# A change to a kernel

A Trainium2 kernel in raw Bass. Each change is traced through the code before it is run; then its result is given, and at the end why.

## The inputs

From the reference program:

~~~python
kernel_name = 'mk_gnn_preln_d2_gnn_r64_57b8d2'
~~~

The reference program's inputs, by name, type and shape:

~~~text
x: float32 [100000, 64]
src: int32 [25000]
dst: int32 [25000]
edge_attr_32: float32 [25000, 32]
L0_gnn_W_conv: float32 [64, 64]
L0_gnn_b_conv: float32 [64]
L0_gnn_W_res: float32 [64, 64]
L0_gnn_b_res: float32 [64]
L0_gnn_gamma: float32 [64]
L0_gnn_beta: float32 [64]
L1_gnn_W_m1: float32 [160, 80]
L1_gnn_b_m1: float32 [80]
L1_gnn_W_m2: float32 [80, 64]
L1_gnn_b_m2: float32 [64]
L1_gnn_W_c1: float32 [128, 96]
L1_gnn_b_c1: float32 [96]
L1_gnn_W_c2: float32 [96, 64]
L1_gnn_b_c2: float32 [64]
~~~

## The kernel

This version passes the check below. Parts that the changes do not touch are left out, as marked.

~~~python
from contextlib import ExitStack
import concourse.bass as bass
from concourse import mybir
F32 = mybir.dt.float32
BF16 = mybir.dt.bfloat16
I32 = mybir.dt.int32
ALU = mybir.AluOpType
ACT = mybir.ActivationFunctionType
AX = mybir.AxisListType.X
P = 128
D = 64
DE = 32
# ... lines 13 to 15 left out
EC = ER * D
EG = P * EJ
R = 16
RD = R * D
K = RD // P
STEP = P * R
HALF = 512
LN_EPS = 1e-5
BN_EPS = 1e-5
SHIFT = 32.0
BEYOND = 1048576
MAGIC = float(0x5F3759DF)
ROOT = 9
XS = 6
CS = 3
RS = 4
# ... lines 32 to 37 stand in the diff
        self.sem, self.incs = sem, incs
    def after(self, step, k=None):
        return step * self.incs + (self.incs if k is None else k)
    def part(self, eng, step, k):
        if step >= 0:
            eng.wait_ge(self.sem, step * self.incs + k)
    def done(self, eng, step):
        self.part(eng, step, self.incs)
class Slots:
    def __init__(self, sems, incs=16):
        self.sems, self.incs = sems, incs
    def of(self, step):
        return self.sems[step % len(self.sems)]
    def after(self, step):
        return (step // len(self.sems) + 1) * self.incs
    def done(self, eng, step):
        if step >= 0:
            eng.wait_ge(self.of(step), self.after(step))
# ... lines 56 to 58 left out
def program(nc, t, out):
# ... lines 60 to 62 left out
    NS = N // STEP
# ... lines 64 to 67 left out
    S = NS + 1
# ... lines 69 to 71 left out
    with ExitStack() as ctx:
        def sb(name, shape, dt=F32):
            return ctx.enter_context(nc.sbuf_tensor(name, shape, dt))
        def pb(name):
            return ctx.enter_context(nc.psum_tensor(name, [P, 2 * HALF], F32))
# ... lines 77 to 80 left out
        def slots(name, n, incs=16):
            return Slots([sem(f"{name}{q}") for q in range(n)], incs)
        agg_rows = nc.dram_tensor("agg_rows", (N, D), F32).ap()
        r_rows = nc.dram_tensor("r_rows", (S, P, RD), F32).ap()
# ... lines 85 to 89 left out
        ident = sb("ident", [P, P])
# ... lines 91 to 118 left out
        xt = [sb(f"xt{q}", [P, RD]) for q in range(XS)]
# ... lines 120 to 124 left out
        cT = [sb(f"cT{b}", [H2, 2, HALF]) for b in range(2)]
# ... lines 126 to 131 left out
        h2 = [xc[1], esq_wide, xc[2], xc[0]]
        rn = rT + rb
        r_junk, zero = rb[0], rb[1]
        rsum = sb("rsum", [P, 2 * S])
        rsq = sb("rsq", [P, S])
# ... lines 137 to 172 left out
        x_ring = [sb(f"x_ring{q}", [P, EC]) for q in range(2)] + [gout[0][:, 0:EC], gout[0][:, EC:2 * EC]]
# ... lines 174 to 178 left out
        W = [pb(f"banks{i}") for i in range(4)]
        def bank(i):
            return W[i // 2][:, (i % 2) * HALF:(i % 2 + 1) * HALF]
# ... lines 182 to 194 left out
        A_x = slots("x_loaded", XS)
# ... lines 196 to 206 left out
        A_st = slots("r_stored", 2)
        G_x = slots("edge_x_gathered", RS, 16 * ER)
        X_st = slots("edge_x_stashed", RS)
        E_x = slots("edge_x_loaded", 4)
        E_sm = slots("same_next_loaded", 2)
# ... lines 212 to 226 left out
        E_st = slots("edge_r_stored", 6)
# ... lines 228 to 231 left out
        G_p = slots("agg_scattered", 4, 16 * EJ)
        G_a = slots("edge_agg_gathered", RS, 16 * EJ)
        Y_st = slots("edge_agg_stashed", RS)
        B_x = slots("x_rows_loaded", XB)
        B_r = slots("r_loaded", 4)
        B_rb = stage("r_normed")
        B_x2 = stage("x2_summed")
        B_cen = stage("x2_centered", 2)
        B_sq = stage("x2_squared")
        B_ss = stage("x2_squares_summed")
        BC_inv = stage("x2_deviations_inverted", ROOT)
        B_h = stage("h2_ready", 2)
        B_t = stage("h2_transposed", 2)
        B_ht = stage("h2T_copied", 2)
        B_c = stage("c_product", 2)
        B_cg = stage("c_gelu", 2)
        B_o = stage("out_product", 2)
        B_og = stage("out_gelu", 2)
# ... lines 250 to 256 stand in the diff
        C_ga = stage("edge_agg_added")
        C_rt = stage("edge_r_transposed")
        C_r = stage("edge_r_normed")
        C_xt = stage("edge_x_transposed")
        C_ft = stage("agg_transposed")
        C_sc = stage("filled_and_summed", 2)
        C_x = stage("edge_x2_summed", 2)
        C_cen = stage("edge_x2_centered")
        C_sq = stage("edge_x2_squared")
        C_ss = stage("edge_x2_squares_summed")
        C_h = stage("edge_h2_ready")
        C_t = stage("edge_h2_transposed")
        C_tc = stage("edge_h2T_copied")
        C_m1 = stage("message1_product")
        C_g1 = stage("message1_gelu")
        C_m2 = stage("message2_product")
# ... lines 273 to 281 left out
        C_put = slots("final_rows_scattered", 4, 16 * EJ)
        main = NS * STEP
        def dense_rows(a, s):
            if s < NS:
                return a[s * STEP:(s + 1) * STEP, :].rearrange("(p r) d -> p (r d)", r=R)
            return a[main:N, :].rearrange("(p r) d -> p (r d)", r=R)
        def nodes_of(s):
            return P if s < NS else PT
# ... lines 290 to 295 left out
        def is_step(s):
            return 0 <= s < S
        def is_half(u):
            return 0 <= u < 2 * S
        def is_group(g):
            return 0 <= g < G
        def blocks(a, p):
            return a if p == P else a.rearrange("f (k n) -> f k n", n=P)[:, :, 0:p]
        def rows(a):
            return a.rearrange("p (r d) -> p r d", d=D)
        def side(a, k):
            return a.rearrange("p (j s d) -> p j s d", s=2, d=D)[:, :, k, :]
        def per_row(a, n=D):
            return a.unsqueeze(2).broadcast_to([a.shape[0], a.shape[1], n])
        def cols(a, w):
# ... lines 311 to 316 stand in the diff
        @block.sync
        def _(sp):
            def load_x(s):
                A_ctr.done(sp, s - XS)
                p = nodes_of(s)
                sp.dma_start(xt[s % XS][0:p, :], dense_rows(x, s)).then_inc(A_x.of(s), 16)
            sp.dma_start(edge_idx[:, :, :], t["edge_idx"][:, 0:2, :]).then_inc(s_idx, 16)
            load_x(0)
            load_x(1)
            sp.dma_start(packed[:, :], t["weights"]).then_inc(s_w, 16)
            load_x(2)
            load_x(3)
            sp.dma_start(zero[:, 0:2 * G * EJ].bitcast(I32).rearrange("p (k n) -> p k n", k=2),
                         t["edge_idx"][:, 2:4, :]).then_inc(s_near, 16)
            sp.dma_start(flat[0:FP, 0:3 * FC].bitcast(I32).rearrange("p (k n) -> p k n", k=3),
# ... lines 332 to 334 left out
            def store_r(s):
                sp.wait_ge(A_relu.sem, A_relu.after(s))
                p = nodes_of(s)
# ... lines 338 to 340 left out
                sp.dma_start(o, i).then_inc(A_st.of(s), 16)
# ... lines 342 to 346 left out
            def stash_x(n0, n1):
                for n in range(n0, n1):
                    g = group_of(n)
                    p = edges_of(g)
                    sp.wait_ge(G_x.of(n), G_x.after(n))
                    sp.dma_start(edge_x[g][0:p, :], x_ring[n % RS][0:p, :]).then_inc(X_st.of(n), 16)
            stashed = 0
            for i in range(PAIRS):
                a = 2 * i
                for s in (a + XS, a + XS + 1):
                    if is_step(s):
                        load_x(s)
                for s in (a - 2, a - 1):
                    if is_step(s):
# ... lines 361 to 366 left out
            def load_edge_x(n):
                E_ctr.done(sp, n - 4)
                sp.wait_ge(X_st.of(n), X_st.after(n))
                g = group_of(n)
                p = edges_of(g)
                sp.dma_start(xe[n % 4][0:p, :], edge_x[g][0:p, :]).then_inc(E_x.of(n), 16)
            def load_same(to, a, g, k, p0, p1, loaded):
                c = edges_of(g) * EJ
                sp.dma_start(to[p0:p1, 0:c], a[g * EG:g * EG + c].unsqueeze(0).broadcast_to([p1 - p0, c]))\
                  .then_inc(loaded.of(k), 16)
# ... lines 377 to 379 left out
            def store_edge_r(n):
# ... lines 381 to 383 left out
                sp.dma_start(edge_r[g][0:p, :], rr[n % 6][0:p, :]).then_inc(E_st.of(n), 16)
            def zero_rows(s):
                p = nodes_of(s)
                sp.dma_start(dense_rows(agg_rows, s), zero[0:p, :]).then_inc(s_zero, 16)
# ... lines 388 to 390 left out
            store_r(S - 1)
            for i in range(PAIRS + 1):
# ... lines 393 to 396 left out
                for n in (a, a + 1):
# ... lines 398 to 401 left out
                    for z in (2 * n, 2 * n + 1):
                        if is_step(z):
# ... lines 404 to 406 left out
            def load_rows(s):
                if s < XS:
                    sp.wait_ge(A_ctr.sem, A_ctr.after(S - 1))
                elif s < XB:
                    sp.wait_ge(E_w.sem, E_w.after(G - 1))
                    sp.wait_ge(E_t.sem, E_t.after(G - 1))
                B_bt.done(sp, s - XB)
                p = nodes_of(s)
                sp.dma_start(blocks(x2T[s % XB][:, :], p), blocks(xT[s], p)).then_inc(B_x.of(s), 16)
            def load_r(s):
                if s == 0:
                    sp.wait_ge(A_rsq.sem, A_rsq.after(S - 1))
                    A_st.all_done(sp, S)
                    sp.wait_ge(s_zero, 16 * S)
                B_x2.done(sp, s - 4)
# ... lines 422 to 430 stand in the diff
                if g < 4:
                    E_st.all_done(sp, G)
                    sp.wait_ge(E_stat.sem, E_stat.after(G - 1))
                p = edges_of(g)
                sp.dma_start(xe[g % 4][0:p, :], edge_x[g][0:p, :]).then_inc(C_ld.of(g), 16)
                sp.dma_start(rr[g % 4][0:p, :], edge_r[g][0:p, :]).then_inc(C_ld.of(g), 16)
                sp.dma_start(ga[g % 4][0:p, :], edge_agg[g][0:p, :]).then_inc(C_ld.of(g), 16)
            def load_attr(g):
                C_m1.done(sp, g - 4)
                c = edges_of(g) * EJ
                q = (g % 4) * DE
                sp.dma_start(attr[q:q + DE, 0:c], eaT[:, g * EG:g * EG + c]).then_inc(C_ea.of(g), 16)
            def load_prev(n):
                C_sc.done(sp, n - MS)
                if n < 2:
                    sp.wait_ge(E_scan.sem, E_scan.after(G - 1))
                elif n < MS:
                    sp.wait_ge(B_x2.sem, B_x2.after(S - 3))
                load_same(mask[n % MS], prev_row, min(n, G - 1), n, 0, D, C_sm)
                load_same(mask[n % MS], prev_row, max(n - LAG, 0), n, D, P, C_sm)
            def stash_agg(g0, g1):
                for g in range(g0, g1):
                    p = edges_of(g)
                    sp.wait_ge(G_a.of(g), G_a.after(g))
                    sp.dma_start(edge_agg[g][0:p, :], agg_ring[g % RS][0:p, :]).then_inc(Y_st.of(g), 16)
            stashed = 0
            for s in range(2):
                load_rows(s)
                load_r(s)
# ... lines 460 to 484 stand in the diff
            for i in range(-1, PAIRS + 2):
                a, b = 2 * i, 2 * i + 1
                if LAG <= b + 2 < G:
                    load_attr(b + 2)
                for n in (a + 4, b + 4):
                    if MS <= n < G + LAG:
                        load_prev(n)
                for g in (a + 6, b + 6):
                    if is_group(g):
                        load_edges(g)
                if LAG <= a + 4 < G:
                    load_attr(a + 4)
                due = min(G, stashed + 3)
                stash_agg(stashed, due)
                stashed = due
            B_st.all_done(sp, S)
            C_put.all_done(sp, G)
        @block.gpsimd
        def _(pool):
            A = nc.gpsimd
            A.memset(ident[:, :], 0.0).then_inc(s_c, 1)
# ... lines 506 to 509 left out
            A.affine_select(out=ident[:, :], in_=ident[:, :], compare_op=ALU.not_equal, fill=1.0,
# ... lines 511 to 521 left out
            def gather_x(n):
# ... lines 523 to 526 left out
                for j in range(EJ):
                    for k, idx in enumerate((dst_idx, src_idx)):
                        c = (2 * j + k) * D
                        gather(x_ring[n % RS][0:p, c:c + D], x, idx_of(idx, g, j, p), G_x.of(n))
            def put_agg(n):
# ... lines 532 to 536 left out
                for j in range(EJ):
                    scatter(agg_rows, idx_of(put_first, g, j, p), agg_of(g, p)[:, j * D:(j + 1) * D], G_p.of(n))
            def gather_agg(g):
# ... lines 540 to 542 left out
                for j in range(EJ):
                    gather(agg_ring[g % RS][0:p, j * D:(j + 1) * D], agg_rows, idx_of(src_idx, g, j, p), G_a.of(g))
            def put_final(g):
# ... lines 546 to 549 left out
                for j in range(EJ):
                    scatter(out, idx_of(put_last, g, j, p), agg_of(g, p)[:, j * D:(j + 1) * D], C_put.of(g))
# ... lines 552 to 556 left out
            pool.wait_ge(s_zero, 16 * S)
# ... lines 558 to 562 left out
            B_st.all_done(pool, S)
# ... lines 564 to 566 left out
        def _(dve):
# ... lines 568 to 581 left out
            def in_stage(st, step):
                k = [0]
                def done(ins):
                    k[0] += 1
                    ins.then_inc(st.sem, 1)
                    st.part(dve, step, k[0])
# ... lines 588 to 596 left out
            def setup_weights():
# ... lines 598 to 611 left out
                V.tensor_tensor(fold[:, :], ident[:, 0:D], ident[:, D:P], ALU.add).then_inc(s_b, 1)
                V.tensor_tensor(less_mean[:, :], less_mean[:, :], ident[:, :], ALU.add).then_inc(s_m, 1)
# ... lines 614 to 630 left out
            def sum_squares(total, squares, squared, step, st):
                squared.done(dve, step)
                V.tensor_reduce(total, rows(squares), AX, ALU.add).then_inc(st.sem, 1)
# ... lines 634 to 637 left out
            def polish(k, p, c0, c1):
# ... lines 639 to 641 left out
                A_inv.part(dve, k, 1)
                V.scalar_tensor_tensor(out=a, in0=half, scalar=-4.0, in1=half, op0=ALU.mult, op1=ALU.mult)\
                 .then_inc(A_inv.sem, 1)
                A_inv.part(dve, k, 2)
                V.tensor_tensor(a, a, v, ALU.mult).then_inc(A_inv.sem, 1)
                A_inv.part(dve, k, 3)
                V.scalar_tensor_tensor(out=root, in0=a, scalar=3.0, in1=half, op0=ALU.add, op1=ALU.mult)\
                 .then_inc(A_inv.sem, 1)
                A_inv.part(dve, k, 4)
            def subtract_mean(tile, source, total, st, step, k):
                V.tensor_reduce(total, rows(source), AX, ALU.add).then_inc(st.sem, 1)
                st.part(dve, step, k)
                V.scalar_tensor_tensor(out=rows(tile), in0=per_row(total), scalar=-1.0 / D, in1=rows(source),
                                       op0=ALU.mult, op1=ALU.add).then_inc(st.sem, 1)
            def relu_scale(tile, source, deviation, st):
                V.scalar_tensor_tensor(out=tile, in0=source, scalar=0.0, in1=per_row(deviation), op0=ALU.max,
                                       op1=ALU.mult).then_inc(st.sem, 1)
            def dstat(i, s, p):
                return stat[0:p, i, (s % 2) * R:(s % 2 + 1) * R]
# ... lines 661 to 663 left out
            def center(s):
                p = nodes_of(s)
                dve.wait_ge(A_x.of(s), A_x.after(s))
                A_t.done(dve, s - 4)
                subtract_mean(xc4[s % 4][0:p, :], xt[s % XS][0:p, :], dstat(0, s, p), A_ctr, s, 1)
            center(0)
            center(1)
            for i in range(PAIRS):
                pair = [s for s in (2 * i, 2 * i + 1) if is_step(s)]
                if i == 4:
                    setup_same()
                for s in pair:
                    p = nodes_of(s)
                    sum_squares(dstat(1, s, p), sq[s % 2][0:p, :], A_sq, s, A_ss)
                if is_step(2 * i + 2):
                    center(2 * i + 2)
                polish(i, nodes_of(pair[-1]), 0, R * len(pair))
                for s in pair:
                    p = nodes_of(s)
                    t_ = rows(xc4[s % 4][0:p, :])
                    relu_scale(t_, t_, dstat(3, s, p), A_h)
                if is_step(2 * i + 3):
# ... lines 686 to 688 left out
            def edge_center(n):
                p = edges_of(group_of(n))
                dve.wait_ge(E_x.of(n), E_x.after(n))
                E_t.done(dve, n - 4)
                E_w.done(dve, n - 4)
                if n == 2:
                    A_t.done(dve, S - 1)
                subtract_mean(ec[n % 4][0:p, :], xe[n % 4][0:p, :], estat(0, n, p), E_ctr, n, 1)
            def edge_score(n):
                p = edges_of(group_of(n))
                t_ = ec[n % 4][0:p, :]
                relu_scale(rows(t_), rows(t_), estat(3, n, p), E_h)
                dve.wait_ge(E_h.sem, E_h.after(n))
                E_sc.done(dve, n - 1)
                V.tensor_tensor(rows(prod[0:p, :]), side(t_, 0), side(t_, 1), ALU.mult).then_inc(E_sc.sem, 1)
                dve.wait_ge(E_sc.sem, E_sc.after(n, 1))
                E_exp.done(dve, n - 2)
                V.tensor_reduce(score[n % 2][0:p, :], rows(prod[0:p, :]), AX, ALU.add).then_inc(E_sc.sem, 1)
# ... lines 707 to 712 left out
            def edge_scan(n):
                c = edges_of(group_of(n)) * EJ
                dve.wait_ge(E_wt.sem, E_wt.after(n))
                dve.wait_ge(E_sm.of(n), E_sm.after(n))
# ... lines 717 to 722 left out
            def edge_finish(n):
# ... lines 724 to 728 left out
                here = rows(agg_of(g, p))
# ... lines 730 to 733 left out
                V.tensor_tensor(here, acc[:, :, 0:D], per_row(i_), ALU.mult).then_inc(E_f.sem, 1)
            def edge_agg_r(n):
# ... lines 736 to 740 left out
                V.tensor_tensor(rows(ragg[n % 2][0:p, :]), rows(agg_of(g, p)), side(rr[n % 6][0:p, :], 0), ALU.mult)\
# ... lines 742 to 766 left out
            def link(ins):
                c[0] += 1
                ins.then_inc(s_bnd, 1)
                dve.wait_ge(s_bnd, c[0])
            dve.wait_ge(A_relu.sem, A_relu.after(S - 1))
            dve.wait_ge(A_rsq.sem, A_rsq.after(S - 1))
# ... lines 773 to 794 left out
            def half_of(u):
                return u // 2, nodes_of(u // 2), slice((u % 2) * HALF, (u % 2 + 1) * HALF)
            def add_r(s):
                p = nodes_of(s)
                here = blocks(x2T[s % XB][:, :], p)
                dve.wait_ge(B_x.of(s), B_x.after(s))
                dve.wait_ge(B_rb.sem, B_rb.after(s))
                V.tensor_tensor(here, here, blocks(rn[s % 4][:, :], p), ALU.add).then_inc(B_x2.sem, 1)
            def sum_x2(s):
                p = nodes_of(s)
                sum_squares(dstat(1, s, p), sq[s % 2][0:p, :], B_sq, s, B_ss)
            def invert_pair(i, midway=None):
                pair = [s for s in (2 * i, 2 * i + 1) if is_step(s)]
                if pair:
                    invert(i, nodes_of(pair[-1]), 0, R * len(pair), BC_inv, B_ss, pair[-1],
                           midway)
                elif midway:
# ... lines 812 to 819 stand in the diff
                here = blocks(x2T[s % XB][:, c], p)
                dve.wait_ge(B_og.sem, u + 1)
# ... lines 822 to 828 stand in the diff
                add_r(s)
            for s in range(2):
                sum_x2(s)
            invert_pair(0)
            for u in range(2):
                relu_half(u)
            for s in range(2, 4):
                add_r(s)
            def each(*todo):
                for do, k in todo:
                    if is_half(k):
# ... lines 840 to 858 stand in the diff
                dve.wait_ge(C_ld.of(g), C_ld.after(g))
                V.tensor_tensor(here, here, rows(ga[g % 4][0:p, :]), ALU.add).then_inc(C_ga.sem, 1)
            def scan(n):
                g = n - LAG
                low, high = is_group(n), is_group(g)
                r_ = slice(0 if low else D, P if high else D)
                c_ = EG if low and high else edges_of(n if low else g) * EJ
                if low:
                    dve.wait_ge(C_ft.sem, C_ft.after(n))
                    C_x.done(dve, n - 2)
                if high:
                    dve.wait_ge(C_g2.sem, C_g2.after(g))
                    C_c.done(dve, g - 2)
                dve.wait_ge(C_sm.of(n), C_sm.after(n))
                C_sc.done(dve, n - 1)
# ... lines 874 to 877 left out
            def sum_x2(g):
                p = edges_of(g)
                c_ = p * EJ
                here = x2e[g % 4][:, 0:c_]
                dve.wait_ge(C_r.sem, C_r.after(g))
                dve.wait_ge(C_xt.sem, C_xt.after(g))
                V.tensor_tensor(here, here, bank(1)[:, 0:c_], ALU.add).then_inc(C_x.sem, 1)
                dve.wait_ge(C_x.sem, C_x.after(g, 1))
                dve.wait_ge(C_sc.sem, C_sc.after(g, 1))
                here = x2e[g % 4][0:D, 0:c_]
                V.scalar_tensor_tensor(out=here, in0=scanned[g % 2][0:D, 0:c_], scalar=bn2[0:D, 0:1], in1=here,
                                       op0=ALU.mult, op1=ALU.add).then_inc(C_x.sem, 1)
            def edge_h2(g):
                p = edges_of(g)
                C_fin.done(dve, g - 6)
                relu_scale(rows(h2e[g % 6][0:p, :]), rows(bank(3 + g % 2)[0:p, :]), estat(3, g, p), C_h)
            def pair_sum(k):
                w, c_ = pair_shape(k)
                here = outT[k % 2][0:w, 0:c_]
                dve.wait_ge(C_og.sem, C_og.after(k))
                V.tensor_tensor(here, here, dst_x2[k % 4][0:w, 0:c_], ALU.add).then_inc(C_g.sem, 1)
            def edge_final(g):
                p = edges_of(g)
                dve.wait_ge(C_bt.sem, C_bt.after(g // 2))
                V.tensor_tensor(rows(agg_of(g, p)), side(bank(7)[0:p, :], g % 2), side(h2e[g % 6][0:p, :], 0), ALU.add)\
# ... lines 903 to 934 left out
        def _(act):
            A = nc.scalar
            act.wait_ge(s_w, 16)
            def square(s, ready, summed, st):
                p = nodes_of(s)
# ... lines 940 to 947 left out
            def copy_hT(s):
                p = nodes_of(s)
                for b in range(2):
                    c = slice(b * HALF, (b + 1) * HALF)
                    A_t.part(act, s, b + 1)
                    A_r.part(act, s - 2, b + 1)
                    A.activation(blocks(hT2[s % 2][:, c], p), blocks(W[0][:, c], p), ACT.Copy).then_inc(A_ht.sem, 1)
            def relu_r(s):
                p = nodes_of(s)
                A_st.done(act, s - 2)
                A_rsq.done(act, s - 2)
                for b in range(2):
                    c = slice(b * HALF, (b + 1) * HALF)
                    act.wait_ge(A_r.sem, A_r.after(s, b + 1))
                    A.activation(blocks(rT[s % 2][:, c], p), blocks(W[1][:, c], p), ACT.Relu, bias=bres2[:, :],
                                 accum_out=rsum[:, 2 * s + b:2 * s + b + 1]).then_inc(A_relu.sem, 1)
            def square_r(s):
                p = nodes_of(s)
# ... lines 966 to 970 left out
            for i in range(PAIRS + 1):
                a, b = 2 * i, 2 * i + 1
                if is_step(b):
                    square(b, A_ctr, A_ss, A_sq)
                if is_step(a - 2):
                    relu_r(a - 2)
                if is_step(a):
                    last = b if is_step(b) else a
                    seed_roots(i, nodes_of(last), 0, R * (last - a + 1), last)
                if is_step(a - 2):
                    square_r(a - 2)
                if is_step(a + 2):
                    square(a + 2, A_ctr, A_ss, A_sq)
                if is_step(a - 1):
                    relu_r(a - 1)
                    square_r(a - 1)
                for s in (a, b):
                    if is_step(s):
# ... lines 989 to 1037 left out
            def norm_r(s):
                p = nodes_of(s)
                here = blocks(rn[s % 4][:, :], p)
                act.wait_ge(B_r.of(s), B_r.after(s))
                A.activation(here, here, ACT.Identity, bias=bn2[:, 1:2], scale=bn2[:, 0:1]).then_inc(B_rb.sem, 1)
            def square_x2(s):
                p = nodes_of(s)
                B_cen.done(act, s)
                B_ss.done(act, s - 2)
                A.activation(sq[s % 2][0:p, :], W[s % 2][0:p, :], ACT.Square).then_inc(B_sq.sem, 1)
            def copy_h2T(u):
                p = nodes_of(u // 2)
                c = slice((u % 2) * HALF, (u % 2 + 1) * HALF)
                act.wait_ge(B_t.sem, u + 1)
                B_c.part(act, u // 2 - 1, u % 2 + 1)
                A.activation(blocks(hT[:, c], p), blocks(bank(6), p), ACT.Copy).then_inc(B_ht.sem, 1)
            def gelu_c(u):
                p = nodes_of(u // 2)
                act.wait_ge(B_c.sem, u + 1)
                B_o.part(act, u // 2 - 1, u % 2 + 1)
                to = cT[u % 2]
                A.activation(blocks(to[:, 0, :], p), blocks(bank(4)[0:H2, :], p), ACT.Gelu, bias=bc1[:, :])
                A.activation(blocks(to[:, 1, :], p), blocks(bank(5)[0:H2, :], p), ACT.Gelu, bias=bc1[:, :])\
                 .then_inc(B_cg.sem, 1)
            def gelu_out(u):
                s, p = u // 2, nodes_of(u // 2)
                c = slice((u % 2) * HALF, (u % 2 + 1) * HALF)
                act.wait_ge(B_o.sem, u + 1)
                B_g.part(act, s - 2, u % 2 + 1)
                A.activation(blocks(gout[s % 2][:, c], p), blocks(bank(7), p), ACT.Gelu, bias=bc2[:, :])\
                 .then_inc(B_og.sem, 1)
            act.wait_ge(s_bnd, BN_DONE)
            norm_r(0)
            norm_r(1)
            square_x2(0)
# ... lines 1073 to 1096 stand in the diff
                C_cen.done(act, g - 4)
                if g == 0:
                    act.wait_ge(E_stat.sem, E_stat.after(G - 1))
                    act.wait_ge(B_c.sem, B_c.after(S - 1))
                c = p * EJ
                A.activation(x2e[g % 4][:, 0:c], bank(1)[:, 0:c], ACT.Identity, bias=bn2[:, 1:2],
                             scale=bn2[:, 0:1]).then_inc(C_r.sem, 1)
            def square_edges(g):
                p = edges_of(g)
# ... lines 1106 to 1112 stand in the diff
                h = (g % 2) * D
                act.wait_ge(C_x.sem, C_x.after(g))
                C_g.done(act, g // 2 - 4)
                if g == 0:
                    act.wait_ge(B_bt.sem, B_bt.after(S - 1))
                A.activation(dst_x2[(g // 2) % 4][h:h + D, 0:p * EJ], x2e[g % 4][0:D, 0:p * EJ], ACT.Copy)
            def copy_edge(g):
                c = edges_of(g) * EJ
                act.wait_ge(C_t.sem, C_t.after(g))
                C_m1.done(act, g - 4)
                if g == 0:
                    act.wait_ge(B_ss.sem, B_ss.after(S - 1))
                A.activation(pairT[g % 4][:, 0:c], bank(5)[:, 0:c], ACT.Copy).then_inc(C_tc.sem, 1)
            def edge_gelu1(g):
                c = edges_of(g) * EJ
                act.wait_ge(C_m1.sem, C_m1.after(g))
                C_m2.done(act, g - 2)
                A.activation(m1T[g % 2][0:H1, 0:c], bank(2)[0:H1, 0:c], ACT.Gelu, bias=bm1[:, :]).then_inc(C_g1.sem, 1)
            def edge_gelu2(g):
                c = edges_of(g) * EJ
                act.wait_ge(C_m2.sem, C_m2.after(g))
                here = bank(0)[D:P, 0:c]
                A.activation(here, here, ACT.Gelu, bias=bm2[D:P, :]).then_inc(C_g2.sem, 1)
# ... lines 1136 to 1141 left out
            def edge_gelu_c(g):
# ... lines 1143 to 1145 left out
                if g == 0:
                    act.wait_ge(B_x2.sem, B_x2.after(S - 1))
# ... lines 1148 to 1169 left out
        def _(pe):
            T = nc.tensor
# ... lines 1172 to 1175 left out
            def transpose_h(s, b, to, st):
                p = nodes_of(s)
                for i in range(4):
                    c = (4 * b + i) * P
                    ins = T.transpose(to[:, c:c + p], xc4[s % 4][0:p, c:c + P], ident[0:p, 0:p])
                ins.then_inc(st.sem, 1)
            def r_product(s, b):
                p = nodes_of(s)
                c = slice(b * HALF, (b + 1) * HALF)
                pe.wait_ge(A_ht.sem, A_ht.after(s, b + 1))
                A_relu.part(pe, s - 1, b + 1)
                T.matmul(blocks(W[1][:, c], p), wres2[:, :], blocks(hT2[s % 2][:, c], p), start=True, stop=True)\
                 .then_inc(A_r.sem, 1)
            for i in range(PAIRS):
                pair = [s for s in (2 * i, 2 * i + 1) if is_step(s)]
                for s in pair:
                    pe.wait_ge(A_h.sem, A_h.after(s))
                    for b in range(2):
                        A_ht.part(pe, s - 1, b + 1)
                        transpose_h(s, b, W[0], A_t)
# ... lines 1196 to 1199 left out
            def transpose_weighted(n):
# ... lines 1201 to 1203 left out
                for j in range(EJ):
                    ins = T.transpose(bank(4 + n % 2)[0:D + 1, j * p:(j + 1) * p], weighted[n % 2][0:p, j, :],
                                      ident[0:p, 0:p])
                ins.then_inc(E_wt.sem, 1)
            def conv_product(n):
                p = edges_of(group_of(n))
                pe.wait_ge(E_scan.sem, E_scan.after(n))
                E_f.part(pe, n - 2, 3)
                if n < 2:
                    pe.wait_ge(A_ht.sem, A_ht.after(S - 1))
                for j in range(EJ):
                    ins = T.matmul(bank(n % 2)[0:p, j * (D + 1):(j + 1) * (D + 1)], sums[n % 2][:, j * p:(j + 1) * p],
                                   wconv[:, :], start=(j == 0), stop=(j == EJ - 1))
                ins.then_inc(E_acc.sem, 1)
            def transpose_edges(n):
# ... lines 1219 to 1221 left out
                for j in range(EJ):
                    ins = T.transpose(bank(6)[:, j * P:j * P + p], ec[n % 4][0:p, j * P:(j + 1) * P], ident[0:p, 0:p])
                ins.then_inc(E_t.sem, 1)
            def edge_r_product(n):
# ... lines 1226 to 1228 left out
                for j in range(EJ):
                    T.matmul(bank(7)[0:p, j * P:(j + 1) * P], heT[n % 2][:, j * P:j * P + p], wres2[:, :],
                             start=(j == 0), stop=False)
                T.matmul(bank(7)[0:p, :], ones16[:, 0:p], b_res, start=False, stop=True).then_inc(E_r.sem, 1)
            def edge_stats(n):
# ... lines 1234 to 1237 left out
                if n == 0:
                    pe.wait_ge(A_relu.sem, A_relu.after(S - 1))
                T.matmul(bank_sum[:, 0:EW], ones[0:p, :], agg_of(g, p), start=(n == 0), stop=False)
                T.matmul(bank_sum[:, EW:2 * EW], twos[0:p, :], ragg[n % 2][0:p, :], start=False, stop=False)
                pe.wait_ge(E_asq.sem, E_asq.after(n))
                T.matmul(bank_sum[:, EW:2 * EW], ones[0:p, :], aggsq[n % 2][0:p, :], start=False, stop=(n == G - 1))\
# ... lines 1244 to 1265 left out
            T.matmul(bank(4)[:, 0:P], ones[:, :], bnz[:, :, :].rearrange("p a d -> p (a d)"),
                     start=True, stop=True).then_inc(s_bnp, 1)
            def center_x2(u):
                s, b = u // 2, u % 2
                p = nodes_of(s)
                pe.wait_ge(B_x2.sem, B_x2.after(s))
                B_h.part(pe, s - 2, b + 1)
                if u == 0:
                    pe.wait_ge(s_m, 2)
                    pe.wait_ge(E_f.sem, E_f.after(G - 1))
                for i in range(4):
                    c = (4 * b + i) * P
                    ins = T.matmul(W[s % 2][0:p, c:c + P], x2T[s % XB][:, c:c + p], less_mean[:, :],
                                   start=(i == 0), stop=(i == 3))
                ins.then_inc(B_cen.sem, 1)
            def transpose_h2(u):
# ... lines 1282 to 1293 stand in the diff
                pe.wait_ge(B_ht.sem, u + 1)
                if u:
                    pe.wait_ge(B_cg.sem, u)
                c = slice((u % 2) * HALF, (u % 2 + 1) * HALF)
                for i in range(2):
                    ins = T.matmul(blocks(bank(4 + i)[0:H2, :], p), wc1_node[i * D:i * D + D, :],
                                   blocks(hT[i * D:i * D + D, c], p), start=True, stop=True)
                ins.then_inc(B_c.sem, 1)
            def out_product(u):
                p = nodes_of(u // 2)
                pe.wait_ge(B_cg.sem, u + 1)
                if u:
                    pe.wait_ge(B_og.sem, u)
                for i in range(2):
                    ins = T.matmul(blocks(bank(7)[i * D:i * D + D, :], p), wc2[:, :], blocks(cT[u % 2][:, i, :], p),
                                   start=True, stop=True)
                ins.then_inc(B_o.sem, 1)
            def transpose_back(u):
# ... lines 1312 to 1319 stand in the diff
                    c = (4 * b + i) * P
                    ins = T.transpose(bank(6)[0:p, i * P:(i + 1) * P], x2T[s % XB][:, c:c + p], ident[:, :])
# ... lines 1322 to 1340 stand in the diff
                return ins
            def transpose_r(g):
                pe.wait_ge(C_ga.sem, C_ga.after(g))
                C_x.part(pe, g - 2 if g % 2 else g - 3, 1)
                C_r.done(pe, g - 1)
                if g == 0:
                    pe.wait_ge(B_h.sem, B_h.after(S - 1))
                edge_blocks(bank(1), rr[g % 4], edges_of(g)).then_inc(C_rt.sem, 1)
            def transpose_x(g):
                pe.wait_ge(C_ld.of(g), C_ld.after(g))
                C_r.done(pe, min(g + 2 - g % 2, G - 1))
                C_x.part(pe, g - 1, 1)
                edge_blocks(bank(1), xe[g % 4], edges_of(g)).then_inc(C_xt.sem, 1)
            def transpose_agg(n):
                p = edges_of(n)
                C_sc.part(pe, n - 1, 1)
                for j in range(EJ):
                    ins = T.transpose(bank(0)[0:D, j * p:(j + 1) * p], agg_of(n, p)[:, j * D:(j + 1) * D], ident[0:p, 0:p])
                ins.then_inc(C_ft.sem, 1)
            def center_edges(g):
# ... lines 1361 to 1364 left out
                if g == 1:
                    pe.wait_ge(B_cg.sem, B_cg.after(S - 1))
                for j in range(EJ):
                    ins = T.matmul(to[0:p, j * P:(j + 1) * P], x2e[g % 4][:, j * p:(j + 1) * p], less_mean[:, :],
                                   start=(j == 0), stop=(j == EJ - 1))
                ins.then_inc(C_cen.sem, 1)
            def transpose_pair(g):
# ... lines 1372 to 1374 left out
                for j in range(EJ):
                    ins = T.transpose(bank(5)[:, j * p:(j + 1) * p], h2e[g % 6][0:p, j * P:(j + 1) * P], ident[0:p, 0:p])
                ins.then_inc(C_t.sem, 1)
            def message1(g):
                c = edges_of(g) * EJ
                k = (g % 4) * DE
                pe.wait_ge(C_ea.of(g), C_ea.after(g))
                C_g1.done(pe, g - 1)
                T.matmul(bank(2)[0:H1, 0:c], wm1_edge[k:k + DE, :], attr[k:k + DE, 0:c], start=True, stop=False)
                pe.wait_ge(C_tc.sem, C_tc.after(g))
                T.matmul(bank(2)[0:H1, 0:c], wm1[:, :], pairT[g % 4][:, 0:c], start=False, stop=True)\
                 .then_inc(C_m1.sem, 1)
            def message2(g):
                c = edges_of(g) * EJ
                pe.wait_ge(C_g1.sem, C_g1.after(g))
                C_sc.part(pe, g - 1 + LAG if g else -1, 1)
                T.matmul(bank(0)[D:P, 0:c], wm2[:, D:P], m1T[g % 2][0:H1, 0:c], start=True, stop=True)\
                 .then_inc(C_m2.sem, 1)
            def edge_c(g):
# ... lines 1394 to 1396 left out
                if g == 0:
                    pe.wait_ge(B_fin.sem, B_fin.after(S - 1))
                T.matmul(bank(6)[0:H2, 0:c], wc1[:, :], scanned[g % 2][:, 0:c], start=True, stop=True)\
                 .then_inc(C_c.sem, 1)
            def pair_out(k):
                C_fin.done(pe, 2 * k - 1)
                if k == 0:
                    pe.wait_ge(B_og.sem, B_og.after(S - 1))
                for g in range(2 * k, min(2 * k + 2, G)):
# ... lines 1406 to 1408 left out
                    ins = T.matmul(bank(7)[h:h + D, 0:c], wc2[:, :], ecT[g % 2][0:H2, 0:c], start=True, stop=True)
                ins.then_inc(C_o.sem, 1)
            def pair_back(k):
# ... lines 1412 to 1414 left out
                for j in range(EJ):
                    ins = T.transpose(bank(7)[0:p, j * P:j * P + w], outT[k % 2][0:w, j * p:(j + 1) * p], ident[0:w, 0:w])
                ins.then_inc(C_bt.sem, 1)
# ... lines 1418 to 1494 left out
def kernel(**inputs):
# ... lines 1496 to 1499 left out
    laid = {"x": np.asarray(inputs["x"]), "edge_attr_t": np.asarray(inputs["edge_attr_32"]).T}
# ... lines 1501 to 1512 left out
~~~

## The check

Each version is built for the chip and then run in the instruction-level simulator with its race detector on. The run must end, and the outputs must be finite and agree with the reference within bounds. A version can fail by a data race, a semaphore race, a deadlock, NaN or inf, wrong values, a read of memory that it has not written, or a refusal by the build. The simulator fills memory that was never written with NaN and refuses most reads of bytes that still belong to an earlier tile.

## Change 1, to the kernel above

~~~diff
--- before.py
+++ after.py
@@ -32,6 +32,7 @@
 MS = 4
 LAG = 4
 XB = 8
+HS = 5
 STASH = 9
 class Stage:
     def __init__(self, sem, incs=1):
@@ -250,7 +251,7 @@
         B_g = stage("x2_plus_out", 2)
         B_bt = stage("x2_plus_out_transposed", 2)
         B_fin = stage("final_row_ready", 2)
-        B_st = slots("final_rows_stored", 4)
+        B_st = slots("final_rows_stored", HS, 32)
         C_ld = slots("edge_rows_loaded", 4, 48)
         C_ea = slots("edge_attr_loaded", 4)
         C_sm = slots("same_prev_loaded", MS, 32)
@@ -311,6 +312,8 @@
             return a.unsqueeze(1).broadcast_to([a.shape[0], w, a.shape[1]])
         def agg_of(g, p):
             return agg[0:p, g * EW:(g + 1) * EW]
+        def h2_half(s, b):
+            return x_ring[b][:, :] if s % HS == 4 else h2[s % HS][:, b * HALF:(b + 1) * HALF]
         def idx_of(a, g, j, p):
             return a[0:p, g * EJ + j:g * EJ + j + 1]
         block = ctx.enter_context(nc.Block())
@@ -422,9 +425,11 @@
                 p = nodes_of(s)
                 sp.dma_start(blocks(rn[s % 4][:, :], p), blocks(r_rows[s], p)).then_inc(B_r.of(s), 16)
             def store_final(s):
-                B_fin.done(sp, s)
-                p = nodes_of(s)
-                sp.dma_start(dense_rows(out, s), h2[s % 4][0:p, :]).then_inc(B_st.of(s), 16)
+                p = nodes_of(s)
+                for b in range(2):
+                    B_fin.part(sp, s, b + 1)
+                    sp.dma_start(dense_rows(out, s)[:, b * HALF:(b + 1) * HALF], h2_half(s, b)[0:p, :])\
+                      .then_inc(B_st.of(s), 16)
             def load_edges(g):
                 C_xt.done(sp, g - 4)
                 sp.wait_ge(Y_st.of(g), Y_st.after(g))
@@ -460,25 +465,28 @@
             for s in range(2, 4):
                 load_rows(s)
                 load_r(s)
-            for s in range(4, XS):
+            for s in range(4, XB):
                 load_rows(s)
-            for s in (4, 5):
+            for s in range(4, 8):
                 load_r(s)
             for i in range(PAIRS + 1):
                 a, b = 2 * i, 2 * i + 1
-                for s in (a + 6, b + 6):
-                    if is_step(s):
-                        load_r(s)
                 if i == PAIRS - 1:
                     for g in range(4):
                         load_edges(g)
                         load_prev(g)
                         load_attr(g)
-                for s in (a - 2, b - 2):
+                if is_step(a - 2):
+                    store_final(a - 2)
+                if i and is_step(a + 6):
+                    load_rows(a + 6)
+                for s in (a + 8, b + 8):
                     if is_step(s):
-                        store_final(s)
-                    if is_step(s + 8):
-                        load_rows(s + 8)
+                        load_r(s)
+                if i and is_step(b + 6):
+                    load_rows(b + 6)
+                if is_step(b - 2):
+                    store_final(b - 2)
                 due = min(40, max(stashed, 3 * (i - STASH)))
                 stash_agg(stashed, due)
                 stashed = due
@@ -812,8 +820,8 @@
                     midway()
             def relu_half(u):
                 s, p, c = half_of(u)
-                B_st.done(dve, s - 4)
-                relu_scale(rows(h2[s % 4][0:p, c]), rows(W[s % 2][0:p, c]), dstat(3, s, p)[:, (u % 2) * 8:(u % 2) * 8 + 8],
+                B_st.done(dve, s - HS)
+                relu_scale(rows(h2_half(s, u % 2)[0:p, :]), rows(W[s % 2][0:p, c]), dstat(3, s, p)[:, (u % 2) * 8:(u % 2) * 8 + 8],
                            B_h)
             def add_out(u):
                 s, p, c = half_of(u)
@@ -822,7 +830,7 @@
                 V.tensor_tensor(here, here, blocks(gout[s % 2][:, c], p), ALU.add).then_inc(B_g.sem, 1)
             def final_half(u):
                 s, p, c = half_of(u)
-                here = h2[s % 4][0:p, c]
+                here = h2_half(s, u % 2)[0:p, :]
                 dve.wait_ge(B_bt.sem, u + 1)
                 V.tensor_tensor(here, bank(6)[0:p, :], here, ALU.add).then_inc(B_fin.sem, 1)
             for s in range(2):
@@ -840,19 +848,19 @@
                         do(k)
             for i in range(PAIRS + 1):
                 a, b, u = 2 * i, 2 * i + 1, 4 * i
-                each((add_out, u - 3), (relu_half, u + 2), (relu_half, u + 3))
+                each((add_out, u - 4), (relu_half, u + 2), (relu_half, u + 3))
                 if is_step(a + 4):
                     add_r(a + 4)
-                each((final_half, u - 3), (add_out, u - 2))
+                each((final_half, u - 4), (add_out, u - 3))
                 if is_step(a + 2):
                     sum_x2(a + 2)
                 if is_step(b + 4):
                     add_r(b + 4)
-                each((final_half, u - 2), (add_out, u - 1))
+                each((final_half, u - 3), (add_out, u - 2))
                 if is_step(b + 2):
                     sum_x2(b + 2)
-                invert_pair(i + 1, lambda: each((final_half, u - 1)))
-                each((add_out, u), (relu_half, u + 4), (final_half, u), (relu_half, u + 5))
+                invert_pair(i + 1, lambda: each((final_half, u - 2)))
+                each((add_out, u - 1), (relu_half, u + 4), (final_half, u - 1), (relu_half, u + 5))
             def add_agg(g):
                 p = edges_of(g)
                 here = side(rr[g % 4][0:p, :], 1)
@@ -1073,24 +1081,20 @@
             square_x2(1)
             norm_r(2)
             norm_r(3)
-            for u in range(2 * S + 2):
+            for u in range(2 * S + 3):
                 s = u // 2
                 if is_half(u):
                     copy_h2T(u)
-                if u % 4 == 0 and is_step(s + 2):
-                    square_x2(s + 2)
-                if u % 4 == 1 and is_step(s + 3):
-                    square_x2(s + 3)
-                if is_half(u - 2):
-                    gelu_out(u - 2)
-                if is_half(u):
-                    gelu_c(u)
+                if is_half(u - 3):
+                    gelu_out(u - 3)
                 if u < 2:
                     norm_r(u + 4)
-                if u % 4 == 2 and is_step(s + 5):
-                    norm_r(s + 5)
-                if u % 4 == 3 and is_step(s + 6):
+                if u % 2 == 0 and is_step(s + 2):
+                    square_x2(s + 2)
+                if u % 2 == 1 and is_step(s + 6):
                     norm_r(s + 6)
+                if is_half(u - 1):
+                    gelu_c(u - 1)
             def norm_edges(g):
                 p = edges_of(g)
                 act.wait_ge(C_rt.sem, C_rt.after(g))
@@ -1106,7 +1110,7 @@
                 C_cen.done(act, g)
                 C_ss.done(act, g - 2)
                 if g == 0:
-                    B_st.done(act, S - 4)
+                    B_st.done(act, S - 3)
                 A.activation(esq[g % 2][0:p, :], bank(3 + g % 2)[0:p, :], ACT.Square).then_inc(C_sq.sem, 1)
             def keep_dst(g):
                 p = edges_of(g)
@@ -1282,12 +1286,12 @@
                 s, b = u // 2, u % 2
                 p = nodes_of(s)
                 pe.wait_ge(B_h.sem, u + 1)
-                B_fin.part(pe, (u - 4) // 2, u % 2 + 1)
+                B_fin.part(pe, (u - 5) // 2, (u - 5) % 2 + 1)
                 if u == 0:
                     pe.wait_ge(s_bnd, BN_DONE)
                 for i in range(4):
                     c = (4 * b + i) * P
-                    ins = T.transpose(bank(6)[:, i * P:i * P + p], h2[s % 4][0:p, c:c + P], ident[0:p, 0:p])
+                    ins = T.transpose(bank(6)[:, i * P:i * P + p], h2_half(s, b)[0:p, i * P:(i + 1) * P], ident[0:p, 0:p])
                 ins.then_inc(B_t.sem, 1)
             def c_product(u):
                 p = nodes_of(u // 2)
@@ -1312,8 +1316,8 @@
                 s, b = u // 2, u % 2
                 p = nodes_of(s)
                 pe.wait_ge(B_g.sem, u + 1)
-                if is_half(u + 3):
-                    pe.wait_ge(B_ht.sem, u + 4)
+                if is_half(u + 4):
+                    pe.wait_ge(B_ht.sem, u + 5)
                 else:
                     pe.wait_ge(B_fin.sem, u)
                 for i in range(4):
@@ -1322,19 +1326,19 @@
                 ins.then_inc(B_bt.sem, 1)
             for u in range(4):
                 center_x2(u)
-            for u in range(2 * S + 3):
+            centers = ((4, 5), (5,), (5,), ())
+            for u in range(2 * S + 4):
                 if is_half(u):
                     transpose_h2(u)
-                if u % 4 < 2:
-                    for k in (u + 4, u + 5) if u % 4 == 0 else (u + 5, u + 6):
-                        if is_half(k):
-                            center_x2(k)
-                if is_half(u - 2):
-                    out_product(u - 2)
                 if is_half(u - 3):
-                    transpose_back(u - 3)
-                if is_half(u):
-                    c_product(u)
+                    out_product(u - 3)
+                for k in centers[u % 4]:
+                    if is_half(u + k):
+                        center_x2(u + k)
+                if is_half(u - 4):
+                    transpose_back(u - 4)
+                if is_half(u - 1):
+                    c_product(u - 1)
             def edge_blocks(to, source, p):
                 for j in range(EJ):
                     ins = T.transpose(to[:, j * p:(j + 1) * p], source[0:p, j * P:(j + 1) * P], ident[0:p, 0:p])
~~~

### Trace

1. Hunks in order.
 - `HS = 5` is added.
 - `B_st` goes from 4 slots of 16 to 5 slots of 32.
 - `h2_half` adds a fifth h2 buffer made of `x_ring[0]` and `x_ring[1]`.
 - `store_final` becomes two DMAs, one per half.
 - SP prelude and loop: the order of `load_rows`, `load_r` and `store_final`.
 - DVE: `relu_half` waits `s - HS`; `final_half` addressing; loop shifted by one half.
 - ACT: loop reordered, `gelu_out(u-3)`, `gelu_c(u-1)`; the `B_st` wait becomes `S - 3`.
 - PE: bank 6 waits, `centers` table, `out_product(u-3)`, `transpose_back(u-4)`, `c_product(u-1)`.

2. Shapes of slot 4. `x_ring[q]` is `[P, EC]`, and `gout[0][:, 0:EC]` and `gout[0][:, EC:2 * EC]` fill the other ring entries. The ring holds `(2j+k)*D` columns. Old waits help fix sizes: `B_st.done(act, S - 4)` guards `esq`, with `esq_wide` as h2[1], so S-4 = 1 mod 4. With RD = 1024 and a gout tile that wide, EC = 512 fits one half. `relu_half` takes 8 rows of 64, also 512. `h2_half(s, b)[0:p, :]` is then legal on DVE, PE and DMA, all in SBUF.

3. Does anything still use `x_ring[0]`, `x_ring[1]` when `relu_half(8)` first writes there? Gathers end with `G_x`, and `stash_x` waits them. `load_edge_x` waits `X_st.of(n)` before each load, and DVE's `edge_center` waits `E_x.of(n)`. The chain covers every n before DVE reaches phase B. Whether `agg_ring` or `ga` shares these bytes sits in lines 174 to 178 and others left out; nothing printed says so.

4. Reuse of h2. `relu_half` for step 5 waits `B_st.done(dve, 0)`, slot 0 at 32, met only by both half stores. Step 9 waits slot 4 at 32; step 10 waits slot 0 at 64. Could the second generation's increments fill an earlier count? Store 5 is issued only after B_fin of step 5, which follows the relu that waited for store 0, so no. Each half store waits `B_fin.part(sp, s, b + 1)`, the count of exactly that `final_half`.

5. The C-phase wait. If S is 49 (NS = 48, which fits the stash limit of 40 and S = 1 mod 4), old 45 % 4 = 1 is `esq_wide`; new 46 % 5 = 1 is again `esq_wide`, and S-3 = 46. That agrees. Later users of xc[0..2] are not in the printed lines; `copy_edge`, `keep_dst` and `norm_edges` show their own phase B waits and none changes.

6. Bank 6. PE trip v does `transpose_h2(v)`, then `transpose_back(v-4)`. `B_fin.part(pe, (u - 5) // 2, (u - 5) % 2 + 1)` needs a count of u-4, so `final_half(u-5)`, the reader of trip v-1's transpose_back, is done. At u = 4, (-1)//2 = -1 skips, and no transpose_back has run yet. `transpose_back(u)` waits `B_ht` u+5, which is `copy_h2T(u+4)`, the h2 transpose just before it. On the tail, u = 94 to 97, it waits `B_fin` u. Both uses are ordered, so a DVE/PE or ACT/PE collision there is excluded.

7. Banks 4, 5, 7 and the copies. `c_product(u)` waits `B_cg` u, `out_product(u)` waits `B_og` u. `gelu_c(u)` waits out_product of u-2 before reusing cT. `copy_h2T(u)` needs c_product(u-2), now issued in PE trip u-1, ahead of it. These waits count halves and do not depend on the shift.

8. Centers: v = 0 gives halves 4, 5; v = 1 gives 6; v = 2 gives 7; v = 4 gives 8, 9. None is missed. Each waits `B_h` of step s-2, same half, after the DVE reduction that follows ACT's square. W[s % 2] is free.

9. Is there a cycle? Take DVE trip i, u = 4i, a = 2i. Halves up to relu(u+1) are issued.
 - `add_out(u-4)` needs PE/ACT trip u-1, which needs relu(u-1) and final(u-6): both done.
 - relu(u+2), relu(u+3) are step a+1 and need store a-4, issued by SP in trip i-1.
 - `final_half(u-4)` needs PE trip u: relu(u), final(u-5), centers u+4, u+5 (B_x2 of a+2, added in trip i-1).
 - `add_out(u-3)` needs gelu_out in ACT trip u, before which only copy_h2T(u) stands.
 - `sum_x2(a+2)` needs square_x2 in ACT trip u, after centers u+4, u+5.
 - `final_half(u-3)` needs PE trip u+1: final(u-4) done, center(u+6) with relu(u+2) done.
 - `sum_x2(b+2)` needs the square in ACT trip u+2, with transpose_h2(u+2) after final(u-3), and center(u+7), which relu(u+3) allows.
 - final(u-2) in midway, add_out(u-1), final(u-1) need PE trips u+2, u+3; relu(u+3) and final(u-2) precede them.
 The order is acyclic on these engines. The body of `invert` is left out; midway now runs a half that PE trip u+2 can supply.

10. Norm and loads. ACT norms steps 4 and 6 at v = 0 and 1 (with 5), then 7 at v = 3, 8 at v = 5. norm_r(6) needs load_r(6), which waits B_x2 of 2, given by the DVE prelude. In general norm_r(a+6) at v = u+1 needs SP trip i-1's load_r, waiting B_x2(a+2), already added. The rn slot count of four is guarded by `B_x2.done(sp, s - 4)`.

11. SP trip i: store a-2, rows a+6 (B_bt of a-2), r a+8 and b+8 (B_x2 of a+4, b+4, added in DVE trip i), rows b+6 (B_bt of b-2), store b-2. DVE trip i needs stores no later than a-3: relu(u+4) is step a+2, and store a-3 is SP trip i-1. It needs rows a+5, loaded in trip i-1. Step 6 and 7 rows come in the prelude through `range(4, XB)`, and `if i and ...` avoids a second load of 6, 7. Trip 1 loads 8 and 9.

12. Last trips with S = 49: SP trip 24 waits `B_x2` of 46 in load_prev; rows 46 and r 46 went out in trips 20 and 19, stores through 45 in trip 23. Trip 25 stores 48. DVE trip 25, u = 100, does add_out and final_half 96, 97. PE range 2*S+4 reaches transpose_back(97); ACT range 2*S+3 reaches gelu_out(97) at u = 100. All halves finish.

13. Entry to phase C on PE: bank 0 and 1 follow `B_h` of S-1; bank 5 follows out_product(97), which waited every `B_cg`; bank 6 waits B_fin, bank 7 B_og. These still hold under the new order.

14. `B_st.all_done` is left out; `Slots` carries `incs`, and two DMAs give 32, matching. The Trainium skill's PSUM and DMA pages ask for ordering by semaphore, and the one full count per slot meets that. One more semaphore is taken; the total cannot be formed.

15. Weighing: no fault follows from the printed lines. The riskiest new access is `relu_half(8)` writing `x_ring[0]`; `sp.wait_ge(X_st.of(n), X_st.after(n))` followed by DVE's E_x wait closes it. What remains is a hidden alias of those two tiles or of xc in phase C, which would show as a race. The forecast is a pass.

Verdict before the run: it passes the check (chance of passing: 75 in 100).

### Result

The version failed with a data race.

~~~text
PsumBankConflict: PSUM bank conflict (core 0): PE WRITE(banks3) and the earlier Activation READ(banks3) both use PSUM bank 6, partitions 0-31, and nothing orders them: the earlier instruction is Activation instruction #596 and engine PE is only synchronized with Activation instructions through #594.
Prior Instruction I-10664 : ACT Activation wait:S[h2_transposed]>=1 out=[dt.float32@hT_set:[[1024, 128], [1, 512]]] in=[dt.float32@banks3_set:[[1024, 128], [1, 512]], 0, 1, 0] func=ActivationFunctionType.Copy  update:S[h2T_copied]++1
Current Instruction I-15440 :  PE Matmult wait:S[h2_ready]>=2 out=[dt.float32@banks3_set:[[1024, 128], [1, 128]]] in=[dt.float32@ident_set:[[128, 128], [1, 128]], dt.float32@xc1_set+512:[[1024, 128], [1, 128]]] start_tensor_calc=True stop_tensor_calc=True is_transpose=True tile_size=(128, 128) tile_position=(0, 0) 
~~~

## Trying a fix

The message sets PE's transpose for `transpose_h2(1)`, which waits for `h2_ready` at 2, against ACT's `copy_h2T(0)`, which reads bank 6. Before the change `c_product(u-1)` ran in PE trip u-1 and waited for `B_ht` at u, so that copy was finished before `transpose_h2(u)` wrote. The change's line `c_product(u - 1)` puts this wait behind the write. In trip u-1 the last copy that `c_product(u-2)` covers is u-2. From u = 5 on, `transpose_back(u-5)` in trip u-1 waits for `B_ht` at u and closes the gap; the writes of u = 1 to 4 have no such wait. Step 6 looked only from the first transpose back onward. The repair has to supply `B_ht` at u before the transposes. Putting it in `transpose_h2` keeps the shifted pipeline, where moving `c_product` would undo it.

~~~diff
--- before.py
+++ after.py
@@ -1287,4 +1287,6 @@
                 p = nodes_of(s)
                 pe.wait_ge(B_h.sem, u + 1)
+                if u:
+                    pe.wait_ge(B_ht.sem, u)
                 B_fin.part(pe, (u - 5) // 2, (u - 5) % 2 + 1)
                 if u == 0:
~~~

Every h2 transpose after the first now follows the copy of the previous half. That copy, `copy_h2T(u-1)`, needs only `transpose_h2(u-1)` and `c_product(u-3)`, both issued in earlier PE trips, so the wait adds no cycle; from u = 5 it repeats a wait already made. The other bank 6 reader is covered by `B_fin`. What remains is a hidden alias of `x_ring[0]` or `x_ring[1]`, or an unprinted wait in phase C, which the early failure could have masked. Chance of passing: 83 in 100.

The patched version passed the check.

The run confirms that `pe.wait_ge(B_ht.sem, u)` cures the fault under the check; the patched version was not run on a chip. No later race showed, so the forecast's possible alias of `x_ring[0]` or `x_ring[1]` did not appear. The wait repeats an order already held from u = 5 on and adds none there. At u = 1 to 4 it removes the unsafe overlap of transpose and copy. The forecast's "needs only" was too narrow: `copy_h2T(u-1)` also stands behind the earlier instructions of ACT's loop, such as `square_x2` and `gelu_c`. What those need from PE is issued in earlier trips too, so the wait still adds no cycle. The delayed `c_product` stays.

## Why change 1 failed

The rule that decides the case is that two engines using one PSUM bank and quadrant must be ordered; it is in the message and in the Trainium skill's PSUM page. Before the change, the `pe.wait_ge(B_ht.sem, u + 1)` in `c_product(u)` gave that order at the end of each PE trip. By that page a chip raises a collision error and the read may be wrong, when the two overlap; even without overlap, an early transpose would overwrite half 0 before it is copied (not run).

The trace in hindsight. Step 6 went wrong. It said "At u = 4, (-1)//2 = -1 skips, and no transpose_back has run yet", and concluded "Both uses are ordered". For `transpose_h2` it treated `final_half` as the only reader of bank 6 to wait for. The skipped `B_fin` wait is itself harmless, since no transpose back has run; the missing order is the one after `copy_h2T`, which the step counted only ahead of `transpose_back`.

Running PE trips 0 and 1 by hand shows `transpose_h2(0)`, centers, then `transpose_h2(1)` with no `B_ht` wait between them.

Step 7 looked at `copy_h2T(u)` only for the reuse of hT, and its remark that these waits "do not depend on the shift" missed that `c_product`'s wait also released bank 6. Step 9 checked for a cycle, which could not show a missing order. Step 5 supposed S = 49 without a printed value. Step 15's "no fault follows from the printed lines" is false for the same reason as step 6: the PE and ACT lines that race are printed.

To carry over. When a software pipeline delays an instruction that carries a wait, find every reuse of memory, PSUM banks included, which that wait ordered for the instructions behind it. Run the first trips by hand, where later stages and their waits are not yet active.
